# A change to a kernel

A Trainium2 kernel in raw Bass. Each change is traced through the code before it is run; then its result is given, and at the end why.

## The inputs

The reference program's inputs, by name, type and shape:

~~~text
x: float32 [64, 64, 1024]
itok_B_3_7: int32 [64]
itok_B_4_50: int32 [64]
L0_cond_A: float32 [8, 1024, 16]
L0_cond_B: float32 [8, 16, 1024]
L0_ffn_W_base: float32 [1024, 1024]
L0_ffn_b_base: float32 [1024]
L0_ffn_lora_A: float32 [16, 8, 1024]
L0_ffn_lora_B: float32 [16, 1024, 8]
L0_ffn_router_W: float32 [16, 1024]
L0_ffn_router_b: float32 [16]
L0_ffn_domain_prior: float32 [16]
L0_ffn_active: int32 [4]
L1_cond_A: float32 [64, 1024, 16]
L1_cond_B: float32 [64, 16, 1024]
L1_ffn_W: float32 [1024, 1024]
L1_ffn_b: float32 [1024]
L1_ffn_A: float32 [4, 8, 1024]
L1_ffn_Bm: float32 [4, 1024, 8]
L1_ffn_Wr: float32 [4, 1024]
~~~

## The kernel

This version passes the check below. Parts that the changes do not touch are left out, as marked.

~~~python
from contextlib import ExitStack
import concourse.bass as bass
from concourse import mybir
F32 = mybir.dt.float32
F32R = mybir.dt.float32r
BF16 = mybir.dt.bfloat16
I32 = mybir.dt.int32
ALU = mybir.AluOpType
ACT = mybir.ActivationFunctionType
AX = mybir.AxisListType
P = 128
D = 1024
KT = D // P
# ... lines 14 to 16 left out
GROUP = 8
STEPS = SEQS // GROUP
TOK = GROUP * LEN
HALF = TOK // 2
HSEQ = GROUP // 2
HR_ = HSEQ * RANK
ADAPT0 = 8
EXP = 4
ER = 8
LR = EXP * ER
FC = EXP * (ER + 1)
HC = P + LR + 2
CH = 4
KC = KT // CH
TT = TOK // P
SLOT = KT * RANK
PACK = KT * (2 * ER + 1) + 2
# ... lines 34 to 39 stand in the diff
L0ROWS = (slice(HR_, P), slice(0, HR_))
E0ROWS = (slice(HR_, HR_ + LR), slice(0, LR))
E1ROWS = (slice(HR_ + LR, P), slice(LR, 2 * LR))
def two_layer_adapter_lora(nc, x_in, id0_row, all_ids, a0, b0_tab, ab1_tab, w0, w1, exp0, exp0_rows,
                           exp1_in, exp1_rows, bias, identity, marks, out):
    with ExitStack() as ctx:
        def sb(name, shape, dt=F32):
            return ctx.enter_context(nc.sbuf_tensor(name, shape, dt))
        def split(name, shape):
            return sb(name + "_hi", shape, F32R), sb(name + "_lo", shape, F32R)
        def sem(name):
            return ctx.enter_context(nc.semaphore(name))
        def bank(name):
            return ctx.enter_context(nc.psum_tensor(name, [P, 512], F32))
        xraw = [sb(f"xraw{i}", [P, KT, TOK]) for i in range(2)]
        slots = [t[:, KC * i:KC * (i + 1), :].rearrange("p k t -> p (k t)") for t in xraw for i in range(CH)]
        xs = split("xs", [P, KT, HALF])
        abraw = sb("abraw", [P, GROUP, 2, SLOT])
# ... lines 58 to 64 stand in the diff
        k1 = split("k1", [P, TOK])
        k2 = split("k2", [P, TOK])
        c0s = split("c0s", [P, TOK])
        cm = sb("cm", [P, TOK])
        sel = sb("sel", [P, 2, P], F32R)
        hsb = sb("hsb", [P, 2, P])
# ... lines 71 to 79 stand in the diff
        ex = sb("ex", [P, TT, EXP])
        rs = sb("rs", [P, 2, TT])
        ident = sb("ident", [P, P])
        mark = sb("mark", [P, HALF + P], BF16)
        mask = mark[:, 0:HALF].rearrange("p (a t) -> p a t", a=1).to_broadcast([P, 2, HALF])
        adapter_of = mark[:, HALF:]
        idi = sb("idi", [P, 2, STEPS], I32)
        idf = sb("idf", [P, 2, STEPS])
        ids = sb("ids", [1, 2 * SEQS + EXP], I32)
        cb = sb("cb", [P, 2, EXP])
# ... lines 90 to 97 stand in the diff
        exp0_raw = lp[:, 0:EXP * PACK].rearrange("p (e n) -> p e n", e=EXP)
        exp0_zl = exp0_raw[:, :, 0:KT * (ER + 1)].rearrange("p e (k c) -> p e k c", k=KT)
        exp0_cols = exp0_raw[:, :, KT * (ER + 1):PACK - 2].rearrange("p e (k r) -> p e k r", k=KT)
# ... lines 101 to 112 stand in the diff
        w1_in = [sem(f"w1_in{i}") for i in range(WRING)]
        x_in_sem = [sem(f"x_in{i}") for i in range(CH)]
        gathered = sem("gathered")
        stored = [sem(f"stored{i}") for i in range(CH)]
# ... lines 117 to 124 stand in the diff
            sem(n) for n in ("f0_done", "f0_hi", "f0_lo", "bias_step", "ln_done"))
        x_hi, x_lo, x_lo_dve, x_used = (sem(n) for n in ("x_hi", "x_lo", "x_lo_dve", "x_used"))
        b_hi, b_lo, a_hi, a_lo = (sem(n) for n in ("b_hi", "b_lo", "a_hi", "a_lo"))
        cm_done, c0_hi, c0_lo, sel_built, sel_done = (
# ... lines 129 to 140 stand in the diff
            body(0, 0, False)
            with eng.Fori(0, (STEPS - 1 - apart) // 2) as turn:
                for u in range(2):
                    body(2 * turn + (u + 1), (u + 1) % 2, False)
            for g in range(STEPS - apart, STEPS):
                body(g, g % 2, g == STEPS - 1)
        def b_quarter(tensor, q):
            return tensor[:, :, q, :].rearrange("p k (b r) -> p b k r", b=HSEQ)
        def b_raw(q):
            seqs = slice(0, HSEQ) if q >= 2 else slice(HSEQ, GROUP)
            raw = abraw[:, seqs, 0, :] if q in (1, 2) else b0raw[:, seqs, :]
            return raw.rearrange("p b (k r) -> p b k r", k=KT)
        a_raw = abraw[:, :, 1, :].rearrange("p b (k r) -> p b k r", k=KT)
        def after_step(eng, signal, count):
            if not (isinstance(count, int) and count == 0):
                eng.wait_ge(signal, count)
        @block.sync
        def _(sp):
            def load_x(g, par, i):
                sp.dma_start(xraw[par][:, KC * i:KC * (i + 1), :],
                             x_in[bass.ds(g, 1), :, KC * i:KC * (i + 1), :]
                             .rearrange("a p k t -> p (a k) t")).then_inc(x_in_sem[i], 16)
            def pick(g):
                return [(sp.value_load(ids[0:1, bass.ds(g * GROUP + b, 1)], min_val=0, max_val=ADAPT0 - 1),
                         sp.value_load(ids[0:1, bass.ds(g * GROUP + (SEQS + b), 1)],
                                       min_val=0, max_val=SEQS - 1)) for b in range(GROUP)]
            def gather(picks, seqs):
                for b in seqs:
                    n0, n1 = picks[b]
                    sp.dma_start(b0raw[:, b, :],
                                 b0_tab[bass.ds(n0, 1)].rearrange("a p n -> p (a n)")).then_inc(gathered, 16)
                    sp.dma_start(abraw[:, b, :, :].rearrange("p a n -> p (a n)"),
                                 ab1_tab[bass.ds(n1, 1)].rearrange("a p n -> p (a n)")).then_inc(gathered, 16)
            def expert(e):
# ... lines 175 to 214 stand in the diff
            gather(picks, range(GROUP))
            for i in range(CH):
                if i == 0:
                    sp.wait_ge(w1_lo, KT)
                if i == CH - 1:
                    sp.wait_ge(rows_lo, 2)
                load_x(1, 1, i)
            def body(g, par, last):
                ahead = not (isinstance(g, int) and g >= STEPS - 2)
                if ahead:
                    picks = pick(g + 2)
                for i in range(CH):
                    sp.wait_ge(d_out, KT * g + KC * (i + 1))
                    sp.dma_start(out[bass.ds(g, 1), :, KC * i:KC * (i + 1), :]
                                 .rearrange("a p k t -> p (a k) t"),
                                 xraw[par][:, KC * i:KC * (i + 1), :]).then_inc(stored[i], 16)
                    if ahead:
                        if i == 0:
                            sp.wait_ge(a_lo, g + 2)
                        else:
                            sp.wait_ge(stored[i - 1], 16 * g + 16)
                            load_x(g + 2, par, i - 1)
                        gather(picks, range(2 * i, 2 * i + 2))
                if ahead:
                    sp.wait_ge(stored[CH - 1], 16 * g + 16)
                    load_x(g + 2, par, CH - 1)
            steps(sp, body, 3)
            for i in range(CH):
                sp.wait_ge(stored[i], 16 * STEPS)
        @block.tensor
        def _(pe):
            def product(acc, left, right, first=True, final=True):
                (lh, ll), (rh, rl) = left, right
# ... lines 248 to 258 stand in the diff
            ALL = slice(None)
            def project(g, half):
                if half == 0:
                    pe.wait_ge(b_lo, 4 * g + 4)
                    after_step(pe, cm_done, g)
                for kc in range(CH):
                    first_step = isinstance(g, int) and g == 0
                    if half == 0 or first_step:
                        pe.wait_ge(x_lo, (CH * half if first_step else 6 * g + 2) + kc + 1)
                    elif kc % 2 == 0:
                        pe.wait_ge(x_lo, 6 * g + 6 + kc // 2 + 1)
                    else:
                        pe.wait_ge(x_lo_dve, 2 * g + (kc // 2 - 1))
                    for k in range(KC * kc, KC * (kc + 1)):
                        cols = tuple(t[:, k, 2 - 2 * half:4 - 2 * half, :].rearrange("p a n -> p (a n)")
                                     for t in bst)
                        mm = product(ps_p[:, half * HALF:(half + 1) * HALF], cols, part(xs, ALL, k, ALL),
                                     k == 0, k == KT - 1)
                    mm.then_inc(x_used, 1)
            pe.wait_ge(a0_lo, 1)
            for k in range(KT):
# ... lines 280 to 287 stand in the diff
                             k == 0, k == KT - 1)
            mm.then_inc(f0_done, 1)
            pe.wait_ge(m0_copy, 2)
            pe.wait_ge(ident_in, 16)
            for k in range(KT):
                to = ps_d[2] if k < KT // 2 else ps_t
                mm = pe.transpose(to[:, (k % 4) * P:(k % 4 + 1) * P], m0f[:, k * P:(k + 1) * P], ident[:])
            mm.then_inc(m0t_done, 1)
            project(0, 0)
            project(0, 1)
            pe.wait_ge(m0t_lo, 2)
# ... lines 299 to 308 stand in the diff
                after_step(pe, c1_done, g)
                for half in range(2):
                    cols = slice(half * HALF, (half + 1) * HALF)
                    pe.matmul(ps_s[:, cols], sel[:, half, :], c0s[0][:, cols], start=True, stop=False,
                              skip_group_check=True)
# ... lines 314 to 331 stand in the diff
                        at = j * P + (j // 2) * HR_
                        mm = pe.transpose(ps_t[:, j * P:(j + 1) * P], lp[:, at:at + P], ident[:])
                    mm.then_inc(t_done, 1)
                pe.wait_ge(a_lo, g + 1)
                after_step(pe, d_out, KT * g)
                wide(0)
                pe.wait_ge(h_copied, g + 1)
                after_step(pe, l_lo, 4 * g)
                pe.transpose(ps_t[:, 0:P], hsb[:, 0, :], ident[:])
                pe.transpose(ps_t[:, P:2 * P], hsb[:, 1, :], ident[:]).then_inc(ht_done, 1)
                pe.wait_ge(k1_lo, g + 1)
                pe.wait_ge(f0_lo, 1)
# ... lines 344 to 356 stand in the diff
                    mm = product(ps_s[:, cols], part(hls, ALL, half, ALL), part(k2, ALL, cols), False, True)
                mm.then_inc(q_done, 1)
                if not last:
                    project(g + 1, 0)
                pe.wait_ge(c1_lo, 2 * g + 2)
                pe.wait_ge(f1_lo, 2 * g + 2)
                route(1, k2, f1s)
                if not last:
                    project(g + 1, 1)
                pe.wait_ge(l_done, 2 * g + 2)
                turn()
# ... lines 368 to 374 stand in the diff
                for m in range(KT):
                    if m >= 3:
                        pe.wait_ge(d_out, KT * g + m - 2)
                        from_layer0(m)
                    for half in range(2):
                        cols = slice(half * HALF, (half + 1) * HALF)
                        mm = product(ps_d[m % 3][:, cols], part(m1x, ALL, half, slice(m * P, (m + 1) * P)),
                                     part(k2, ALL, cols), False, True)
                    mm.then_inc(d_done, 1)
            steps(pe, body)
        @block.scalar
        def _(act):
            def copy(dst, src):
                return act.activation(dst, src, ACT.Copy)
            def split_x(g, par, half, chunks=range(CH)):
                n = 2 * g + half
                for i in chunks:
                    act.wait_ge(x_in_sem[i], 16 * g + 16)
                    if not (isinstance(n, int) and n == 0):
                        act.wait_ge(x_used, CH * n + (i + 1 - CH))
                    copy(xs[0][:, KC * i:KC * (i + 1), :],
                         xraw[par][:, KC * i:KC * (i + 1), half * HALF:(half + 1) * HALF]).then_inc(x_hi, 1)
            def split_b(g):
                act.wait_ge(gathered, 16 * 2 * GROUP * (g + 1))
                for q in QUARTERS:
                    copy(b_quarter(bst[0], q), b_raw(q)).then_inc(b_hi, 1)
            def split_a(g):
                act.wait_ge(gathered, 16 * 2 * GROUP * (g + 1))
                copy(a1s[0][:].rearrange("p k (b r) -> p b k r", b=GROUP), a_raw).then_inc(a_hi, 1)
            def c0_high(g):
                act.wait_ge(cm_done, g + 1)
                copy(c0s[0][:], cm[:]).then_inc(c0_hi, 1)
            act.wait_ge(a0_in, 16)
# ... lines 408 to 445 stand in the diff
                    c0_high(0)
            act.wait_ge(rows_in, 16 * (EXP + 1))
            for half in range(2):
                copy(m1x[0][L0ROWS[half], half, :], rows_raw[L0ROWS[0], :]).then_inc(rows_hi, 1)
            def body(g, par, last):
                act.wait_ge(h_sum, 2 * g + 2)
# ... lines 452 to 469 stand in the diff
                copy(hts[0][:], ps_t[:, 0:P]).then_inc(ht_hi, 1)
                for half in range(2):
                    rows = E0ROWS[half]
                    copy(hls[0][rows, half, :], ps_t[rows, P:2 * P]).then_inc(ht_hi, 1)
                softmax_exp(0)
# ... lines 475 to 486 stand in the diff
                    copy(k2[0][L1ROWS[half], cols], cm[L1ROWS[half], cols]).then_inc(c1_hi, 1)
                if not last:
                    split_x(g + 1, 1 - par, 1)
                softmax_exp(1)
                if not last:
                    split_a(g + 1)
                coef_high(1)
                if not last:
                    c0_high(g + 1)
            steps(act, body)
        @block.vector
        def _(dve):
            def low(dst, whole, high):
                return dve.tensor_tensor(dst, whole, high.bitcast(F32), ALU.subtract)
            def masked(g):
                dve.wait_ge(x_used, 2 * CH * (g + 1))
                dve.tensor_tensor(cm[:].rearrange("p (a t) -> p a t", a=2),
                                  ps_p[:].rearrange("p (a t) -> p a t", a=2), mask, ALU.mult).then_inc(cm_done, 1)
            def select(g):
                after_step(dve, sel_done, g)
                for half in range(2):
                    dve.tensor_scalar(sel[:, half, :], adapter_of, idf[:, half, bass.ds(g, 1)], None,
                                      ALU.is_equal).then_inc(sel_built, 1)
            def c0_low(g):
                dve.wait_ge(c0_hi, g + 1)
                low(c0s[1][:], cm[:], c0s[0][:]).then_inc(c0_lo, 1)
            def split_b(g):
                for n, q in enumerate(QUARTERS):
                    dve.wait_ge(b_hi, 4 * g + n + 1)
                    low(b_quarter(bst[1], q), b_raw(q), b_quarter(bst[0], q)).then_inc(b_lo, 1)
            def split_x_odd(g, par):
                for i in (1, 3):
# ... lines 519 to 525 stand in the diff
            dve.wait_ge(a0_hi, 1)
            low(a1s[1][:].rearrange("p k n -> p (k n)"), a0raw, a1s[0][:].rearrange("p k n -> p (k n)")
# ... lines 528 to 558 stand in the diff
            dve.memset(lp[:], 0.0).then_inc(init_done, 1)
            dve.wait_ge(marks_in, 32)
# ... lines 561 to 567 stand in the diff
                    select(0)
                    c0_low(0)
            dve.wait_ge(rows_hi, 2)
            for half in range(2):
                low(m1x[1][L0ROWS[half], half, :], rows_raw[L0ROWS[0], :], m1x[0][L0ROWS[0], 0, :]
                    ).then_inc(rows_lo, 1)
            dve.wait_ge(init_done, 2)
            def body(g, par, last):
                whole = hsb[:].rearrange("p a n -> p (a n)")
                dve.wait_ge(h_done, g + 1)
                for half in range(2):
                    dve.tensor_reduce(whole[L1ROWS[half], 0:HC],
                                      ps_h[L1ROWS[1 - half], 0:2 * HC].rearrange("p (a n) -> p n a", a=2),
# ... lines 581 to 609 stand in the diff
                    dve.tensor_reduce(rs[:, 0, :], ex[:], AX.X, ALU.add).then_inc(sm_step, 1)
                    dve.wait_ge(sm_step, at + 4)
                    dve.reciprocal(rs[:, 1, :], rs[:, 0, :]).then_inc(sm_step, 1)
                    dve.wait_ge(sm_step, at + 5)
                    dve.scalar_tensor_tensor(out=lg[:], in0=ex[:], scalar=2.0,
                                             in1=rs[:, 1, :].rearrange("p (j a) -> p j a", a=1)
                                             .to_broadcast([P, TT, EXP]),
                                             op0=ALU.mult, op1=ALU.mult).then_inc(alpha_done, 1)
# ... lines 618 to 624 stand in the diff
                dve.wait_ge(ht_hi, 3 * g + 3)
                low(hts[1][:], ps_t[:, 0:P], hts[0][:])
                for half in range(2):
                    rows = E0ROWS[half]
                    ins = low(hls[1][rows, half, :], ps_t[rows, P:2 * P], hls[0][rows, half, :])
                ins.then_inc(ht_lo, 1)
# ... lines 631 to 644 stand in the diff
                                         op0=ALU.add, op1=ALU.mult).then_inc(qm_done, 1)
                dve.wait_ge(qm_done, g + 1)
                dve.tensor_tensor(cm[:], cm[:], ps_s[:], ALU.add).then_inc(c1_done, 1)
                for half in range(2):
                    cols = slice(half * HALF, (half + 1) * HALF)
# ... lines 650 to 656 stand in the diff
                coef_low(1)
                if not last:
                    masked(g + 1)
                for m in range(KT):
                    dve.wait_ge(d_done, KT * g + m + 1)
                    dve.scalar_tensor_tensor(out=xraw[par][:, m, :], in0=ps_d[m % 3][:],
                                             scalar=bsum[:, m:m + 1], in1=xraw[par][:, m, :],
                                             op0=ALU.add, op1=ALU.add).then_inc(d_out, 1)
                    if not last and m == 1:
                        select(g + 1)
# ... lines 667 to 670 left out
        def _(pool):
            def low(dst, whole, high):
                return pool.tensor_tensor(dst, whole, high.bitcast(F32), ALU.subtract)
            def split_x(g, par, half, chunks):
                for i in chunks:
                    pool.wait_ge(x_hi, 2 * CH * g + CH * half + i + 1)
                    low(xs[1][:, KC * i:KC * (i + 1), :],
                        xraw[par][:, KC * i:KC * (i + 1), half * HALF:(half + 1) * HALF],
                        xs[0][:, KC * i:KC * (i + 1), :]).then_inc(x_lo, 1)
            def split_a(g):
                pool.wait_ge(a_hi, g + 1)
                low(a1s[1][:].rearrange("p k (b r) -> p b k r", b=GROUP), a_raw,
                    a1s[0][:].rearrange("p k (b r) -> p b k r", b=GROUP)).then_inc(a_lo, 1)
            split_x(0, 0, 0, range(CH))
            split_a(0)
            split_x(0, 0, 1, range(CH))
            def body(g, par, last):
                if not last:
                    split_x(g + 1, 1 - par, 0, range(CH))
# ... lines 690 to 692 left out
def kernel(x, itok_B_3_7, itok_B_4_50, L0_cond_A, L0_cond_B, L0_ffn_W_base, L0_ffn_b_base, L0_ffn_lora_A,
# ... lines 694 to 708 left out
    marks = np.concatenate([
# ... lines 710 to 712 left out
    row_ids = np.repeat(id0.reshape(STEPS, 2, HSEQ).transpose(1, 2, 0), RANK, axis=1)
    none = np.full_like(row_ids[0], -1)
    named = {
        "x_in": x.reshape(STEPS, TOK, KT, P).transpose(0, 3, 2, 1),
        "id0_row": np.stack([np.concatenate([none, row_ids[0]]), np.concatenate([row_ids[1], none])], axis=1),
# ... lines 718 to 723 left out
        "w0": W0.T.reshape(KT, P, D),
        "w1": W1.T.reshape(KT, P, D),
        "exp0": np.concatenate([
            tiles(np.concatenate([EA, RW[:, None, :]], axis=1)).transpose(0, 2, 3, 1).reshape(n_exp, P, -1),
            EB.reshape(n_exp, KT, P, ER).transpose(0, 2, 1, 3).reshape(n_exp, P, -1),
            np.repeat(np.stack([Rb, prior], axis=1)[:, None, :], P, axis=1)], axis=2),
        "exp0_rows": EB.transpose(0, 2, 1),
        "exp1_in": tiles(np.concatenate([LA, WR[:, None, :]], axis=1)).transpose(2, 3, 0, 1).reshape(P, -1),
        "exp1_rows": LB.transpose(0, 2, 1).reshape(LR, D),
        "bias": tiles(np.stack([b0, b1])).transpose(1, 0, 2),
        "identity": np.eye(P, dtype=np.float32),
        "marks": marks,
# ... lines 736 to 746 left out
    return y.transpose(0, 3, 2, 1).reshape(SEQS, LEN, D)
~~~

## The check

Each version is built for the chip and then run in the instruction-level simulator with its race detector on. The run must end, and the outputs must be finite and agree with the reference within bounds. A version can fail by a data race, a semaphore race, a deadlock, NaN or inf, wrong values, a read of memory that it has not written, or a refusal by the build. The simulator fills memory that was never written with NaN and refuses most reads of bytes that still belong to an earlier tile.

## Change 1, to the kernel above

~~~diff
--- before.py
+++ after.py
@@ -34,6 +34,10 @@
 SLOTS = 2 * CH
 SPARE = SLOTS - 1
 WRING = 3
+WIDE = D + FC
+WIDE_PARTS = ((slice(0, 384), 0), (slice(768, WIDE), 1), (slice(384, 768), 2))
+F_PART = 1
+F_AT = D - 768
 QUARTERS = (2, 3, 0, 1)
 EPS = 1e-12
 L1ROWS = (slice(0, HR_), slice(HR_, P))
@@ -58,7 +62,7 @@
         b0raw = sb("b0raw", [P, GROUP, SLOT])
         bst = split("bst", [P, KT, 4, HR_])
         a1s = split("a1s", [P, KT, GROUP * RANK])
-        w1s = split("w1s", [P, KT, D])
+        w1s = split("w1s", [P, KT, WIDE])
         m0s = split("m0s", [P, D])
         hr = sb("hr", [P, KT, 2, HC], F32R)
         m1x = split("m1x", [P, 2, D])
@@ -71,9 +75,8 @@
         hb = hsb[:, 1, LR:LR + 1]
         hts = tuple(t[:, 0:P] for t in c0s)
         hls = split("hls", [P, 2, P])
-        f0s = split("f0s", [P, FC])
-        f1s = split("f1s", [P, 2, FC])
-        exp1s = sb("exp1s", [P, KT, 2, FC], F32R)
+        f0s = sb("f0s", [P, 2, FC], F32R)
+        f1s = sb("f1s", [P, 2, 2, FC], F32R)
         lp = sb("lp", [P, TT * P + HR_])
         lg = sb("lg", [P, TT, EXP])
         mx = sb("mx", [P, TT])
@@ -90,8 +93,8 @@
         bia = sb("bia", [P, 2, KT])
         bsum = sb("bsum", [P, KT])
         hr_hi, hr_lo = hr[:, :, 0, :], hr[:, :, 1, :]
-        exp1_hi, exp1_lo = exp1s[:, :, 0, :], exp1s[:, :, 1, :]
-        f1f = hsb[:, 0, 0:FC]
+        exp1_hi, exp1_lo = (w[:, :, D:WIDE] for w in w1s)
+        zs = hsb[:].rearrange("p a n -> p (a n)")[:, 0:TT * FC].rearrange("p (j e c) -> p j e c", j=TT, e=EXP)
         a0raw = m0f = rows_raw = slots[SPARE]
         w0raw = [slots[k] if k < SPARE else slots[CH - 1] for k in range(KT)]
         w1raw = [slots[CH + k % WRING] for k in range(KT)]
@@ -101,12 +104,9 @@
         exp0_routerb, exp0_prior = exp0_raw[:, :, PACK - 2], exp0_raw[:, :, PACK - 1]
         exp0s = tuple(t[:, 0:KT * FC].rearrange("p (k c) -> p k c", c=FC) for t in c0s)
         exp1_raw = cm[:, 0:KT * FC].rearrange("p (k c) -> p k c", c=FC)
-        w0s = tuple(m[:] for m in m1x)
+        w0s = tuple(w[:, :, 0:D] for w in w1s)
         ps_p, ps_s, ps_z, ps_h, ps_t = (bank(n) for n in ("ps_p", "ps_s", "ps_z", "ps_h", "ps_t"))
         ps_d = [bank(f"ps_d{i}") for i in range(3)]
-        z_of = [ps_z[:, i * TT * FC:(i + 1) * TT * FC].rearrange("p (j e c) -> p j e c", j=TT, e=EXP)
-                for i in range(2)]
-        ps_f = ps_h[:, 2 * HC:2 * HC + 2 * FC]
         ids_in, ident_in, marks_in, exp0_in, exp1_sem, rows_in, a0_in = (
             sem(n) for n in ("ids_in", "ident_in", "marks_in", "exp0_in", "exp1_in", "rows_in", "a0_in"))
         w0_in = [sem(f"w0_in{i}") for i in range(KT)]
@@ -117,8 +117,8 @@
         init_done = sem("init_done")
         a0_hi, a0_lo, small_hi, small_lo, rows_hi, rows_lo = (
             sem(n) for n in ("a0_hi", "a0_lo", "small_hi", "small_lo", "rows_hi", "rows_lo"))
-        w0_hi, w0_lo, w0_used, w1_hi, w1_lo = (
-            sem(n) for n in ("w0_hi", "w0_lo", "w0_used", "w1_hi", "w1_lo"))
+        w0_hi, w0_lo, w1_hi, w1_lo = (
+            sem(n) for n in ("w0_hi", "w0_lo", "w1_hi", "w1_lo"))
         m0_done, m0_hi, m0_copy, m0_lo, m0t_done, m0t_hi, m0t_lo = (
             sem(n) for n in ("m0_done", "m0_hi", "m0_copy", "m0_lo", "m0t_done", "m0t_hi", "m0t_lo"))
         f0_done, f0_hi, f0_lo, bias_step, ln_done = (
@@ -129,12 +129,11 @@
             sem(n) for n in ("cm_done", "c0_hi", "c0_lo", "sel_built", "sel_done"))
         k1_hi, k1_lo, h_done, h_sum, h_copied, ht_done, ht_hi, ht_lo = (
             sem(n) for n in ("k1_hi", "k1_lo", "h_done", "h_sum", "h_copied", "ht_done", "ht_hi", "ht_lo"))
-        m1_done, m1_hi, m1_lo, f1_done, f1_sum, f1_hi, f1_lo = (
-            sem(n) for n in ("m1_done", "m1_hi", "m1_lo", "f1_done", "f1_sum", "f1_hi", "f1_lo"))
+        m1_done, m1_hi, m1_lo, f1_lo = (sem(n) for n in ("m1_done", "m1_hi", "m1_lo", "f1_lo"))
         z_done, sm_step, exp_done, alpha_done, l_done, t_done, l_hi, l_lo = (
             sem(n) for n in ("z_done", "sm_step", "exp_done", "alpha_done", "l_done", "t_done", "l_hi", "l_lo"))
-        q_done, qm_done, c1_done, c1_hi, c1_lo = (
-            sem(n) for n in ("q_done", "qm_done", "c1_done", "c1_hi", "c1_lo"))
+        z_sum, q_done, qm_done, c1_done, c1_hi, c1_lo = (
+            sem(n) for n in ("z_sum", "q_done", "qm_done", "c1_done", "c1_hi", "c1_lo"))
         d_done, d_out = sem("d_done"), sem("d_out")
         block = ctx.enter_context(nc.Block())
         def steps(eng, body, apart=1):
@@ -175,40 +174,40 @@
                 return sp.value_load(ids[0:1, 2 * SEQS + e:2 * SEQS + e + 1], min_val=0, max_val=15)
             sp.dma_start(ids[:], all_ids).then_inc(ids_in, 16)
             sp.dma_start(a0raw, a0).then_inc(a0_in, 16)
-            for k in range(KT):
-                if k == SPARE:
-                    sp.wait_ge(w0_lo, CH)
+            for k in range(SPARE):
                 sp.dma_start(w0raw[k], w0[k]).then_inc(w0_in[k], 16)
-                if k == 2:
-                    sp.wait_ge(ids_in, 16)
-                    experts = [expert(e) for e in range(EXP)]
-                    for e, n in enumerate(experts):
-                        sp.dma_start(exp0_raw[:, e, :], exp0[bass.ds(n, 1)].rearrange("a p n -> p (a n)")
-                                     ).then_inc(exp0_in, 16)
-                if k == 3:
-                    sp.dma_start(ident[:], identity).then_inc(ident_in, 16)
-                    sp.dma_start(exp1_raw.rearrange("p k c -> p (k c)"), exp1_in).then_inc(exp1_sem, 16)
-                    sp.dma_start(bia[:], bias).then_inc(exp1_sem, 16)
-                    picks = pick(0)
-                if k >= 4:
-                    gather(picks, range(2 * k - 8, 2 * k - 6))
-            for i in range(CH):
-                if i == CH - 1:
-                    sp.wait_ge(w0_lo, KT)
-                load_x(0, 0, i)
-                if i == 0:
-                    sp.dma_start(mark[:], marks).then_inc(marks_in, 16)
-                    sp.dma_start(idi[:], id0_row).then_inc(marks_in, 16)
+            sp.wait_ge(ids_in, 16)
+            experts = [expert(e) for e in range(EXP)]
+            for e, n in enumerate(experts):
+                sp.dma_start(exp0_raw[:, e, :], exp0[bass.ds(n, 1)].rearrange("a p n -> p (a n)")
+                             ).then_inc(exp0_in, 16)
+            picks = pick(0)
+            sp.wait_ge(w0_lo, CH)
+            sp.dma_start(w0raw[SPARE], w0[SPARE]).then_inc(w0_in[SPARE], 16)
+            sp.dma_start(ident[:], identity).then_inc(ident_in, 16)
+            gather(picks, range(HSEQ))
+            load_x(0, 0, 0)
+            gather(picks, range(HSEQ, GROUP))
+            load_x(0, 0, 1)
+            sp.dma_start(exp1_raw.rearrange("p k c -> p (k c)"), exp1_in).then_inc(exp1_sem, 16)
+            sp.dma_start(bia[:], bias).then_inc(exp1_sem, 16)
+            load_x(0, 0, 2)
+            sp.wait_ge(w0_lo, KT)
+            load_x(0, 0, CH - 1)
+            sp.dma_start(mark[:], marks).then_inc(marks_in, 16)
+            sp.dma_start(idi[:], id0_row).then_inc(marks_in, 16)
             for k in range(KT):
                 if k >= WRING:
                     sp.wait_ge(w1_lo, k - WRING + 1)
                 sp.dma_start(w1raw[k], w1[k]).then_inc(w1_in[k % WRING], 16)
-            sp.wait_ge(m0t_done, 1)
-            for e, n in enumerate(experts):
-                r0 = E0ROWS[0].start + e * ER
-                sp.dma_start(rows_raw[r0:r0 + ER, :],
-                             exp0_rows[bass.ds(n, 1)].rearrange("a r o -> (a r) o")).then_inc(rows_in, 16)
-            sp.dma_start(rows_raw[E1ROWS[0], :], exp1_rows).then_inc(rows_in, 16)
+                if k == 4:
+                    sp.wait_ge(m0t_done, 1)
+                    for e, n in enumerate(experts):
+                        r0 = E0ROWS[0].start + e * ER
+                        sp.dma_start(rows_raw[r0:r0 + ER, :],
+                                     exp0_rows[bass.ds(n, 1)].rearrange("a r o -> (a r) o")
+                                     ).then_inc(rows_in, 16)
+                    sp.dma_start(rows_raw[E1ROWS[0], :], exp1_rows).then_inc(rows_in, 16)
             picks = pick(1)
             sp.wait_ge(b_lo, 4)
             sp.wait_ge(a_lo, 1)
@@ -248,11 +247,11 @@
                 pe.matmul(acc, lh, rh, start=first, stop=False, skip_group_check=True)
                 pe.matmul(acc, lh, rl, start=False, stop=False, skip_group_check=True)
                 return pe.matmul(acc, ll, rh, start=False, stop=final, skip_group_check=True)
-            def stacked(acc, high, low, right, k):
+            def stacked(acc, high, low, right, first=True, final=True):
                 n = right.shape[-1]
-                pe.matmul(acc, high, right.rearrange("p a n -> p (a n)"), start=(k == 0), stop=False,
+                pe.matmul(acc, high, right.rearrange("p a n -> p (a n)"), start=first, stop=False,
                           skip_group_check=True)
-                return pe.matmul(acc[:, 0:n], low, right[:, 0, :], start=False, stop=(k == KT - 1),
+                return pe.matmul(acc[:, 0:n], low, right[:, 0, :], start=False, stop=final,
                                  skip_group_check=True)
             def part(pair, *index):
                 return tuple(t[index] for t in pair)
@@ -280,8 +279,8 @@
                 pe.wait_ge(w0_lo, k + 1)
                 for h in range(2):
                     mm = product(ps_d[h][:], part(a1s, ALL, k, ALL),
-                                 tuple(w[:, k % 2, h * 512:(h + 1) * 512] for w in w0s), k == 0, k == KT - 1)
-                mm.then_inc(w0_used, 1)
+                                 tuple(w[:, k, h * 512:(h + 1) * 512] for w in w0s), k == 0, k == KT - 1)
+            mm.then_inc(m0_done, 1)
             pe.wait_ge(small_lo, 1)
             for k in range(KT):
                 mm = product(ps_z[:, 0:FC], part(a1s, ALL, k, ALL), part(exp0s, ALL, k, ALL),
@@ -299,10 +298,11 @@
             pe.wait_ge(small_lo, 4)
             pe.wait_ge(init_done, 2)
             def body(g, par, last):
-                after_step(pe, f1_lo, 2 * g)
+                after_step(pe, h_sum, 2 * g)
                 for k in range(KT):
                     high, low = (t[:, k, 1:3, :].rearrange("p a n -> p (a n)") for t in bst)
-                    mm = stacked(ps_h[:, 0:2 * HC], high, low, hr[:, k, :, :], k)
+                    mm = stacked(ps_h[:, 0:2 * HC], high, low, hr[:, k, :, :],
+                                 k == 0, k == KT - 1)
                 mm.then_inc(h_done, 1)
                 pe.wait_ge(sel_built, 2 * g + 2)
                 pe.wait_ge(c0_lo, g + 1)
@@ -314,18 +314,19 @@
                     mm = pe.matmul(ps_s[:, cols], sel[:, half, :], c0s[1][:, cols], start=False, stop=True,
                                    skip_group_check=True)
                 mm.then_inc(sel_done, 1)
-                def wide(h):
+                def wide(n):
+                    cols, at = WIDE_PARTS[n]
                     for k in range(KT):
-                        if isinstance(g, int) and g == 0 and h == 0:
+                        if isinstance(g, int) and g == 0 and n == 0:
                             pe.wait_ge(w1_lo, k + 1)
-                        mm = product(ps_d[h][:], part(a1s, ALL, k, ALL),
-                                     part(w1s, ALL, k, slice(h * 512, (h + 1) * 512)), k == 0, k == KT - 1)
+                        mm = product(ps_d[at][:, 0:cols.stop - cols.start], part(a1s, ALL, k, ALL),
+                                     part(w1s, ALL, k, cols), k == 0, k == KT - 1)
                     mm.then_inc(m1_done, 1)
                 def route(layer, coefs, weights):
                     for j in range(TT):
-                        w = part(weights, ALL, j // 2, ALL) if layer else part(weights, ALL, ALL)
-                        at = layer * TT * FC + j * FC
-                        mm = product(ps_z[:, at:at + FC], part(coefs, ALL, slice(j * P, (j + 1) * P)), w)
+                        high, low = part(coefs, ALL, slice(j * P, (j + 1) * P))
+                        mm = stacked(ps_z[:, j * 2 * FC:(j + 1) * 2 * FC], high, low,
+                                     weights[:, j // 2, :, :] if layer else weights[:])
                     mm.then_inc(z_done, 1)
                 def turn():
                     for j in range(TT):
@@ -344,13 +345,11 @@
                 after_step(pe, l_done, 2 * g)
                 route(0, k1, f0s)
                 wide(1)
+                wide(2)
                 pe.wait_ge(l_done, 2 * g + 1)
                 pe.wait_ge(ht_lo, g + 1)
                 turn()
                 product(ps_s[:], part(hts, ALL, ALL), part(k1, ALL, ALL), True, False)
-                for k in range(KT):
-                    mm = stacked(ps_f, a1s[0][:, k, :], a1s[1][:, k, :], exp1s[:, k, :, :], k)
-                mm.then_inc(f1_done, 1)
                 pe.wait_ge(l_lo, 4 * g + 2)
                 for half in range(2):
                     cols = slice(half * HALF, (half + 1) * HALF)
@@ -368,7 +367,7 @@
                 def from_layer0(m):
                     product(ps_d[m % 3][:], part(m0s, ALL, slice(m * P, (m + 1) * P)), part(k1, ALL, ALL),
                             True, False)
-                pe.wait_ge(m1_lo, 4 * g + 4)
+                pe.wait_ge(m1_lo, 6 * g + 6)
                 for m in range(3):
                     from_layer0(m)
                 pe.wait_ge(l_lo, 4 * g + 4)
@@ -408,38 +407,36 @@
             copy(a1s[0][:].rearrange("p k n -> p (k n)"), a0raw).then_inc(a0_hi, 1)
             for k in range(KT):
                 act.wait_ge(w0_in[k], 16)
-                if k >= 2:
-                    act.wait_ge(w0_used, k - 1)
-                copy(w0s[0][:, k % 2, :], w0raw[k]).then_inc(w0_hi, 1)
-                if k == 4:
+                copy(w0s[0][:, k, :], w0raw[k]).then_inc(w0_hi, 1)
+                if k == 6:
                     act.wait_ge(exp0_in, 16 * EXP)
                     copy(exp0s[0].rearrange("p k (e c) -> p e k c", e=EXP), exp0_zl).then_inc(small_hi, 1)
                     copy(hr_hi[:, :, P:P + LR].rearrange("p k (e r) -> p e k r", e=EXP), exp0_cols
                          ).then_inc(small_hi, 1)
-                if k == 6:
-                    act.wait_ge(exp1_sem, 32)
-                    copy(exp1_hi, exp1_raw).then_inc(small_hi, 1)
-                    copy(hr_hi[:, :, P + LR:P + LR + 1], bia[:, 0, :].rearrange("p (k a) -> p k a", a=1)
-                         ).then_inc(small_hi, 1)
-            act.wait_ge(w0_used, KT)
+            act.wait_ge(bias_step, 1)
+            act.activation(cb[:, 1, :], cb[:, 0, :], ACT.Ln).then_inc(ln_done, 1)
+            act.activation(ex[:, 0, :], cb[:, 0, :], ACT.Exp)
+            act.wait_ge(m0_done, 1)
             act.wait_ge(a0_lo, 1)
             for h in range(2):
+                copy(m0f[:, h * 512:(h + 1) * 512], ps_d[h][:]).then_inc(m0_copy, 1)
                 copy(m0s[0][:, h * 512:(h + 1) * 512], ps_d[h][:]).then_inc(m0_hi, 1)
-                copy(m0f[:, h * 512:(h + 1) * 512], ps_d[h][:]).then_inc(m0_copy, 1)
             act.wait_ge(f0_done, 1)
-            copy(f0s[0][:], ps_z[:, 0:FC]).then_inc(f0_hi, 1)
+            copy(f0s[:, 0, :], ps_z[:, 0:FC]).then_inc(f0_hi, 1)
             split_b(0)
             act.wait_ge(m0t_done, 1)
             for h, src in enumerate((ps_d[2], ps_t)):
                 copy(hr_hi[:, 4 * h:4 * h + 4, 0:P], src[:].rearrange("p (k n) -> p k n", n=P)
                      ).then_inc(m0t_hi, 1)
             split_x(0, 0, 0)
+            act.wait_ge(exp1_sem, 32)
+            copy(exp1_hi, exp1_raw).then_inc(small_hi, 1)
+            copy(hr_hi[:, :, P + LR:P + LR + 1], bia[:, 0, :].rearrange("p (k a) -> p k a", a=1)
+                 ).then_inc(small_hi, 1)
             split_a(0)
-            act.wait_ge(bias_step, 2)
-            act.activation(cb[:, 1, :], cb[:, 0, :], ACT.Ln).then_inc(ln_done, 1)
             for k in range(KT):
                 act.wait_ge(w1_in[k % WRING], 16 * (k // WRING + 1))
-                copy(w1s[0][:, k, :], w1raw[k]).then_inc(w1_hi, 1)
+                copy(w1s[0][:, k, 0:D], w1raw[k]).then_inc(w1_hi, 1)
                 if k < CH:
                     split_x(0, 0, 1, [k])
                 if k == 5:
@@ -452,18 +449,22 @@
                 copy(hsb[:, 1, HR_:HR_ + LR], hsb[:, 1, 0:LR]).then_inc(h_copied, 1)
                 act.wait_ge(sel_done, g + 1)
                 copy(k1[0][:], ps_s[:]).then_inc(k1_hi, 1)
-                act.wait_ge(m1_done, 2 * g + 1)
-                def wide_high(h):
+                def wide_high(n):
+                    cols, at = WIDE_PARTS[n]
+                    width = min(cols.stop, D) - cols.start
+                    act.wait_ge(m1_done, 3 * g + n + 1)
                     for half in range(2):
-                        copy(m1x[0][L1ROWS[half], half, h * 512:(h + 1) * 512],
-                             ps_d[h][L1ROWS[half], :]).then_inc(m1_hi, 1)
+                        if n == F_PART:
+                            copy(f1s[L1ROWS[half], half, 0, :], ps_d[at][L1ROWS[half], F_AT:F_AT + FC])
+                        copy(m1x[0][L1ROWS[half], half, cols.start:cols.start + width],
+                             ps_d[at][L1ROWS[half], 0:width]).then_inc(m1_hi, 1)
                 def coef_high(layer):
                     act.wait_ge(t_done, 2 * g + layer + 1)
                     for half in range(2):
                         rows, cols = (E0ROWS, E1ROWS)[layer][half], slice(half * HALF, (half + 1) * HALF)
                         copy(k2[0][rows, cols], ps_t[rows, cols]).then_inc(l_hi, 1)
                 def softmax_exp(layer):
-                    act.wait_ge(sm_step, 10 * g + 5 * layer + 3)
+                    act.wait_ge(sm_step, 9 * g + 4 * layer + 3)
                     act.activation(ex[:], lg[:], ACT.Exp).then_inc(exp_done, 1)
                 wide_high(0)
                 act.wait_ge(ht_done, g + 1)
@@ -475,12 +476,9 @@
                 if not last:
                     split_b(g + 1)
                     split_x(g + 1, 1 - par, 0)
+                wide_high(1)
                 coef_high(0)
-                act.wait_ge(m1_done, 2 * g + 2)
-                wide_high(1)
-                act.wait_ge(f1_sum, g + 1)
-                for half in range(2):
-                    copy(f1s[0][L1ROWS[half], half, :], f1f[L1ROWS[half], :]).then_inc(f1_hi, 1)
+                wide_high(2)
                 act.wait_ge(c1_done, g + 1)
                 for half in range(2):
                     cols = slice(half * HALF, (half + 1) * HALF)
@@ -519,7 +517,7 @@
                     dve.wait_ge(x_hi, 2 * CH * g + CH + i + 1)
                     low(xs[1][:, KC * i:KC * (i + 1), :], xraw[par][:, KC * i:KC * (i + 1), HALF:],
                         xs[0][:, KC * i:KC * (i + 1), :]).then_inc(x_lo_dve, 1)
-            for t in (*hls, *f1s, *k2):
+            for t in (*hls, f1s, *k2):
                 dve.memset(t[:].bitcast(F32), 0.0)
             dve.memset(hr[:, :, :, HC - 1:HC].bitcast(F32), 0.0)
             dve.memset(hsb[:, 1, :], 0.0).then_inc(init_done, 1)
@@ -528,31 +526,30 @@
                 ).then_inc(a0_lo, 1)
             for k in range(KT):
                 dve.wait_ge(w0_hi, k + 1)
-                low(w0s[1][:, k % 2, :], w0raw[k], w0s[0][:, k % 2, :]).then_inc(w0_lo, 1)
-                if k == 4:
+                low(w0s[1][:, k, :], w0raw[k], w0s[0][:, k, :]).then_inc(w0_lo, 1)
+                if k == 6:
                     dve.wait_ge(small_hi, 2)
                     low(exp0s[1].rearrange("p k (e c) -> p e k c", e=EXP), exp0_zl,
                         exp0s[0].rearrange("p k (e c) -> p e k c", e=EXP)).then_inc(small_lo, 1)
                     low(hr_lo[:, :, P:P + LR].rearrange("p k (e r) -> p e k r", e=EXP), exp0_cols,
                         hr_hi[:, :, P:P + LR].rearrange("p k (e r) -> p e k r", e=EXP)).then_inc(small_lo, 1)
-                if k == 6:
-                    dve.wait_ge(small_hi, 4)
-                    low(exp1_lo, exp1_raw, exp1_hi).then_inc(small_lo, 1)
-                    low(hr_lo[:, :, P + LR:P + LR + 1], bia[:, 0, :].rearrange("p (k a) -> p k a", a=1),
-                        hr_hi[:, :, P + LR:P + LR + 1]).then_inc(small_lo, 1)
+                    dve.tensor_scalar(cb[:, 0, :], exp0_prior, EPS, None, ALU.add).then_inc(bias_step, 1)
             for h in range(2):
-                dve.wait_ge(m0_copy, h + 1)
+                dve.wait_ge(m0_hi, h + 1)
                 low(m0s[1][:, h * 512:(h + 1) * 512], ps_d[h][:], m0s[0][:, h * 512:(h + 1) * 512]
                     ).then_inc(m0_lo, 1)
-            dve.tensor_tensor(bsum[:], bia[:, 0, :], bia[:, 1, :], ALU.add).then_inc(bias_step, 1)
-            dve.tensor_scalar(cb[:, 0, :], exp0_prior, EPS, None, ALU.add).then_inc(bias_step, 1)
             dve.wait_ge(f0_hi, 1)
-            low(f0s[1][:], ps_z[:, 0:FC], f0s[0][:]).then_inc(f0_lo, 1)
+            low(f0s[:, 1, :], ps_z[:, 0:FC], f0s[:, 0, :]).then_inc(f0_lo, 1)
             split_b(0)
             for h, src in enumerate((ps_d[2], ps_t)):
                 dve.wait_ge(m0t_hi, h + 1)
                 low(hr_lo[:, 4 * h:4 * h + 4, 0:P], src[:].rearrange("p (k n) -> p k n", n=P),
                     hr_hi[:, 4 * h:4 * h + 4, 0:P]).then_inc(m0t_lo, 1)
+            dve.wait_ge(small_hi, 4)
+            low(exp1_lo, exp1_raw, exp1_hi).then_inc(small_lo, 1)
+            low(hr_lo[:, :, P + LR:P + LR + 1], bia[:, 0, :].rearrange("p (k a) -> p k a", a=1),
+                hr_hi[:, :, P + LR:P + LR + 1]).then_inc(small_lo, 1)
+            dve.tensor_tensor(bsum[:], bia[:, 0, :], bia[:, 1, :], ALU.add).then_inc(bias_step, 1)
             dve.wait_ge(ln_done, 1)
             dve.tensor_tensor(cb[:, 0, :], cb[:, 1, :], exp0_routerb, ALU.add).then_inc(bias_step, 1)
             dve.wait_ge(bias_step, 3)
@@ -561,7 +558,7 @@
             dve.tensor_copy(idf[:], idi[:]).then_inc(bias_step, 1)
             for k in range(KT):
                 dve.wait_ge(w1_hi, k + 1)
-                low(w1s[1][:, k, :], w1raw[k], w1s[0][:, k, :]).then_inc(w1_lo, 1)
+                low(w1s[1][:, k, 0:D], w1raw[k], w1s[0][:, k, 0:D]).then_inc(w1_lo, 1)
                 if k == 5:
                     dve.wait_ge(bias_step, 4)
                     masked(0)
@@ -581,29 +578,38 @@
                                       AX.X, ALU.add).then_inc(h_sum, 1)
                 dve.wait_ge(k1_hi, g + 1)
                 low(k1[1][:], ps_s[:], k1[0][:]).then_inc(k1_lo, 1)
-                def wide_low(h):
+                def wide_low(n):
+                    cols, at = WIDE_PARTS[n]
+                    width = min(cols.stop, D) - cols.start
+                    to = slice(cols.start, cols.start + width)
                     for half in range(2):
-                        dve.wait_ge(m1_hi, 4 * g + 2 * h + half + 1)
-                        low(m1x[1][L1ROWS[half], half, h * 512:(h + 1) * 512], ps_d[h][L1ROWS[half], :],
-                            m1x[0][L1ROWS[half], half, h * 512:(h + 1) * 512]).then_inc(m1_lo, 1)
+                        dve.wait_ge(m1_hi, 6 * g + 2 * n + half + 1)
+                        low(m1x[1][L1ROWS[half], half, to], ps_d[at][L1ROWS[half], 0:width],
+                            m1x[0][L1ROWS[half], half, to]).then_inc(m1_lo, 1)
+                        if n == F_PART:
+                            low(f1s[L1ROWS[half], half, 1, :], ps_d[at][L1ROWS[half], F_AT:F_AT + FC],
+                                f1s[L1ROWS[half], half, 0, :]).then_inc(f1_lo, 1)
                 def coef_low(layer):
                     for half in range(2):
                         rows, cols = (E0ROWS, E1ROWS)[layer][half], slice(half * HALF, (half + 1) * HALF)
                         dve.wait_ge(l_hi, 4 * g + 2 * layer + half + 1)
                         low(k2[1][rows, cols], ps_t[rows, cols], k2[0][rows, cols]).then_inc(l_lo, 1)
                 def softmax(layer):
-                    z = z_of[layer]
-                    at = 10 * g + 5 * layer
+                    at = 9 * g + (4 if layer else 0)
                     dve.wait_ge(z_done, 2 * g + layer + 1)
+                    dve.tensor_reduce(zs, ps_z[:, 0:TT * 2 * FC].rearrange("p (j a e c) -> p j e c a", j=TT,
+                                                                           a=2, e=EXP),
+                                      AX.X, ALU.add).then_inc(z_sum, 1)
+                    dve.wait_ge(z_sum, 2 * g + layer + 1)
+                    logits = zs[:, :, :, ER]
                     if layer == 0:
-                        dve.tensor_tensor(lg[:], z[:, :, :, ER],
-                                          cb[:, 0:1, :].to_broadcast([P, TT, EXP]), ALU.add).then_inc(sm_step, 1)
-                    else:
-                        dve.tensor_copy(lg[:], z[:, :, :, ER]).then_inc(sm_step, 1)
-                    dve.wait_ge(sm_step, at + 1)
-                    dve.tensor_reduce(mx[:], lg[:], AX.X, ALU.max).then_inc(sm_step, 1)
+                        dve.tensor_tensor(lg[:], logits, cb[:, 0:1, :].to_broadcast([P, TT, EXP]), ALU.add
+                                          ).then_inc(sm_step, 1)
+                        dve.wait_ge(sm_step, at + 1)
+                        logits = lg[:]
+                    dve.tensor_reduce(mx[:], logits, AX.X, ALU.max).then_inc(sm_step, 1)
                     dve.wait_ge(sm_step, at + 2)
-                    dve.tensor_tensor(lg[:], lg[:],
+                    dve.tensor_tensor(lg[:], logits,
                                       mx[:].rearrange("p (j a) -> p j a", a=1).to_broadcast([P, TT, EXP]),
                                       ALU.subtract).then_inc(sm_step, 1)
                     dve.wait_ge(exp_done, 2 * g + layer + 1)
@@ -618,7 +624,7 @@
                     dve.wait_ge(alpha_done, 2 * g + layer + 1)
                     to = lp[:, HR_:HR_ + TT * P].rearrange("p (j e r) -> p j e r", j=TT, r=ER)[
                         :, :, layer * EXP:(layer + 1) * EXP, :]
-                    dve.tensor_tensor(to, z[:, :, :, 0:ER],
+                    dve.tensor_tensor(to, zs[:, :, :, 0:ER],
                                       lg[:].rearrange("p j (e a) -> p j e a", a=1)
                                       .to_broadcast([P, TT, EXP, ER]), ALU.mult).then_inc(l_done, 1)
                 wide_low(0)
@@ -631,14 +637,8 @@
                 softmax(0)
                 if not last:
                     split_b(g + 1)
+                wide_low(1)
                 coef_low(0)
-                dve.wait_ge(f1_done, g + 1)
-                dve.tensor_reduce(f1f, ps_f.rearrange("p (a n) -> p n a", a=2), AX.X, ALU.add
-                                  ).then_inc(f1_sum, 1)
-                for half in range(2):
-                    dve.wait_ge(f1_hi, 2 * g + half + 1)
-                    low(f1s[1][L1ROWS[half], half, :], f1f[L1ROWS[half], :], f1s[0][L1ROWS[half], half, :]
-                        ).then_inc(f1_lo, 1)
                 dve.wait_ge(q_done, g + 1)
                 q = ps_s[:].rearrange("p (a t) -> p a t", a=2)
                 dve.scalar_tensor_tensor(out=q, in0=q, scalar=hb, in1=mask,
@@ -650,7 +650,7 @@
                     dve.wait_ge(c1_hi, 2 * g + half + 1)
                     low(k2[1][L1ROWS[half], cols], cm[L1ROWS[half], cols], k2[0][L1ROWS[half], cols]
                         ).then_inc(c1_lo, 1)
-                wide_low(1)
+                wide_low(2)
                 if not last:
                     split_x_odd(g + 1, 1 - par)
                 softmax(1)
~~~

### Trace

1. Hunks in order.
   - Constants WIDE, WIDE_PARTS, F_PART and F_AT are added.
   - `w1s` widens to WIDE. `f0s`/`f1s` become stacked, `exp1s` moves into `w1s[:, :, D:WIDE]`, `zs` aliases `hsb`, and `w0s` aliases `w1s` instead of `m1x`. `z_of` and `ps_f` go.
   - Semaphores: `w0_used`, `f1_done`, `f1_sum` and `f1_hi` go; `z_sum` is added.
   - SP: the prologue is reordered, and the row loads move inside the w1 loop.
   - PE: `stacked` takes first/final, `m0_done` is incremented, there are three `wide` parts, `route` is stacked in ps_z, and ps_h waits `h_sum`.
   - ACT and DVE: new prologue order, `wide_high`/`wide_low` by part, `bias_step` reordered, `sm_step` 9 per step.

2. Shapes. E0ROWS and E1ROWS give HR_+2·LR = 128 with LR = 32, so HR_ = 64. FC = 36, HC = 162, WIDE = 1060. The ps_p view against the mask gives TOK = 512 and TT = 4. The parts are 384 columns, 292 and 384, each under 512 fp32, so one bank each. In part 1, expert columns start at 1024-768 = 256 = F_AT and end at 292. m1x width there is min(1060,1024)-768 = 256. The three parts cover 0 to 1024 once. The `w1s` growth of 2·8·36·4 = 2304 bytes equals the removed `exp1s`; f0s and f1s keep their size.

3. Does w0 in `w1s` get overwritten by w1 too early? ACT's w1 copies come after `act.wait_ge(m0_done, 1)`, which PE raises on its last w0 product. DVE's w1 lows wait `w1_hi`. The expert columns lie above D, disjoint from w0. Closed.

4. Raw slots. w0[0..6] fill slots 0..6 and a0 fills slot 7. w0[7] goes to slot 3 after `w0_lo` 4. `load_x(0,0,0..2)` overwrites slots 0..2 after the same wait; chunk 3 follows `w0_lo` 8, as do w1's slots 4..6. w1[3] waits `w1_lo` 1 and w1[7] waits 5. The rows overwrite slot 7 after `m0t_done`, so the transposes have read m0f. ACT wrote m0f after `a0_lo`. Closed.

5. Can SP's wait for `m0t_done` at k == 4 hang? PE needs w0, a0, `small_lo` 1, `m0_copy` 2 and `ident_in`, all fed earlier by SP. ACT then needs gathered 256, x chunks 0..3 and exp1_sem 32, issued before w1. DVE needs `small_hi` 4 from ACT before `split_a(0)`, then `ln_done` and marks_in 32. ACT and DVE therefore reach the w1 loop without any w1 tile. PE's `project(0,1)` gets its x from that loop, ahead of PE's `small_lo` 4, and Pool's order (x half 0, a, x half 1) matches ACT's. No cycle.

6. Experts 0: lp is filled by exp0_in, ACT reads at k == 6 after waiting 64, DVE after `small_hi` 2. `bias_step` now counts prior add 1, bsum 2, router add 3, idf 4; waits of 1, 3 and 4 fit. bsum reads bia after `small_hi` 4, which follows exp1_sem 32.

7. The new `act.activation(ex[:, 0, :], cb[:, 0, :], ACT.Exp)` carries no increment, and DVE later overwrites cb[:, 0, :] after `ln_done`, raised before this Exp. Is that a race? Between them DVE waits `m0_hi`, `f0_hi`, `m0t_hi` and `small_hi` 4, all raised by ACT instructions after the Exp. The Trainium skill's PSUM page calls ScalarE's queue strict FIFO, and increments attached to an instruction fire on its completion. Ordered through `small_hi`.

8. m0 evacuation: ACT copies m0f, then m0s with `m0_hi`; DVE waits `m0_hi` h+1, so both ACT reads of ps_d[h] are over before DVE reads that bank. While ACT is on bank 1, DVE is on bank 0. PE's transposes write ps_d[2] and ps_t.

9. `zs` covers hsb flat columns 0..143. `hb` is column 128+32 = 160, so it survives until the q instruction. PE's hsb transposes precede route(0), whose `z_done` DVE awaits; ACT's column copy preceded the transposes by `h_copied`. The next step's `h_sum` reductions rewrite 0..161 on all rows; columns from 162 are untouched by zs. The last zs read is by DVE itself, in the instruction that raises `l_done`; PE's turn() waits for that, ACT's coef_high(1) for `t_done`, and DVE's coef_low(1) for `l_hi`, so DVE knows its read complete. Closed.

10. ps_z. Each j occupies 72 columns, 288 in total. `stacked` starts over 72, then adds low·high to the first 36; the next j's start clears bits of a finished group only. The sum over a gives hi·hi + lo·hi + hi·lo. Layer 1 overwrites layer 0: PE waits `c1_lo`, which DVE raises after softmax(0). Next step's route(0) waits `l_done` 2g. The reduce view has four free dimensions j,e,c,a; e and c are contiguous with each other, and the SBUF page names a 4-D operand layout, so nothing printed refuses it. Only one PSUM input.

11. sm_step. Layer 0, g = 0: add 1, max 2, subtract 3, sum 4, reciprocal 5. Layer 1, at = 4: max 6, subtract 7, sum 8, reciprocal 9. DVE waits 6, 8, 9 and ACT waits 4+3 = 7. At g = 1 layer 0 starts from 9 and layer 1's `at` is 13; the last step repeats the pattern. z_sum waits 2g+layer+1 match one increment per call.

12. Wide parts. m1_done rises 3 per step; ACT waits 3g+n+1. m1_hi and m1_lo rise 6; DVE waits 6g+2n+half+1, PE waits 6g+6. For n = 1, ACT copies f1s before the m1x copy that increments `m1_hi`, so DVE's f1 low sees it. Does DVE collide with ACT in ps_d[1]? DVE half 0 reads rows 0..63 while ACT half 1 reads 64..127, different quadrants. DVE's f1 low increments `f1_lo`, not m1_lo, but the later 6g+6 low follows it in the same FIFO. f1_lo is 2 per step, matching 2g+2. Rewriting f1s next step follows wide(1), after the previous route(1).

13. First use of banks: ps_d[2] at g = 0 follows `m0t_lo` 2; later steps follow `d_out` 8g before wide(0). ps_h is now read only by the reductions, two `h_sum` per step, matching 2g. hsb, f1s and k2 zeros are covered by `init_done`. m1x rows: L0ROWS from the row loads and L1ROWS from the parts fill everything.

14. Body deadlock: DVE's wide_low(1) needs only ACT's wide_high(1), fed by PE before its `l_done` wait. ACT's wide_high(2) needs wide(2), issued without a further wait. coef_low(0) then feeds `l_lo` 4g+2, and q, c1, `f1_lo` and route(1) proceed. split_a(g+1) follows layer 1's exp, hence after wide(2) has read a1s.

15. No fault stands. The riskiest new access is `zs` over hsb, closed by `dve.wait_ge(z_done, 2 * g + layer + 1)` and the column of `hb`; a smaller doubt is the builder's view of the four-dimension reduce. The forecast is a pass.

Verdict before the run: it passes the check (chance of passing: 87 in 100).

### Result

The version passed the check.

## Why change 1 passed

A near version failed with a data race:

~~~text
PsumBankConflict: PSUM bank conflict (core 0): DVE READ(ps_d1) and the earlier Activation READ(ps_d1) both use PSUM bank 6, partitions 0-31, and nothing orders them: the earlier instruction is Activation instruction #64 and engine DVE is only synchronized with Activation instructions through #63.
Prior Instruction I-3354 : ACT Activation out=[dt.float32r@f1s_set:[[144, 64], [1, 36]]] in=[dt.float32@ps_d1_set+256:[[512, 64], [1, 36]], 0, 1, 0] func=ActivationFunctionType.Copy  update:S[f1_hi]++1
[cut]
~~~

From that version to this one:

~~~diff
--- before.py
+++ after.py
@@ -130,6 +130,5 @@
         k1_hi, k1_lo, h_done, h_sum, h_copied, ht_done, ht_hi, ht_lo = (
             sem(n) for n in ("k1_hi", "k1_lo", "h_done", "h_sum", "h_copied", "ht_done", "ht_hi", "ht_lo"))
-        m1_done, m1_hi, m1_lo, f1_hi, f1_lo = (
-            sem(n) for n in ("m1_done", "m1_hi", "m1_lo", "f1_hi", "f1_lo"))
+        m1_done, m1_hi, m1_lo, f1_lo = (sem(n) for n in ("m1_done", "m1_hi", "m1_lo", "f1_lo"))
         z_done, sm_step, exp_done, alpha_done, l_done, t_done, l_hi, l_lo = (
             sem(n) for n in ("z_done", "sm_step", "exp_done", "alpha_done", "l_done", "t_done", "l_hi", "l_lo"))
@@ -456,9 +455,8 @@
                     act.wait_ge(m1_done, 3 * g + n + 1)
                     for half in range(2):
+                        if n == F_PART:
+                            copy(f1s[L1ROWS[half], half, 0, :], ps_d[at][L1ROWS[half], F_AT:F_AT + FC])
                         copy(m1x[0][L1ROWS[half], half, cols.start:cols.start + width],
                              ps_d[at][L1ROWS[half], 0:width]).then_inc(m1_hi, 1)
-                        if n == F_PART:
-                            copy(f1s[L1ROWS[half], half, 0, :], ps_d[at][L1ROWS[half], F_AT:F_AT + FC]
-                                 ).then_inc(f1_hi, 1)
                 def coef_high(layer):
                     act.wait_ge(t_done, 2 * g + layer + 1)
@@ -590,5 +588,4 @@
                             m1x[0][L1ROWS[half], half, to]).then_inc(m1_lo, 1)
                         if n == F_PART:
-                            dve.wait_ge(f1_hi, 2 * g + half + 1)
                             low(f1s[L1ROWS[half], half, 1, :], ps_d[at][L1ROWS[half], F_AT:F_AT + FC],
                                 f1s[L1ROWS[half], half, 0, :]).then_inc(f1_lo, 1)
~~~

The tightest place is bank `ps_d[1]` in part 1. There ACT makes two reads per half, one into `f1s` and one into `m1x`, and DVE reads the same rows of the same bank for its lows. DVE's first low waits only for `m1_hi`.

In this version `copy(f1s[L1ROWS[half], half, 0, :], ...)` is issued first, and the `m1x` copy that follows carries `.then_inc(m1_hi, 1)`. ScalarE's queue is strict FIFO (Trainium skill, PSUM page), so `m1_hi` implies that both ACT reads of that half are over.

The near version incremented `m1_hi` on the `m1x` copy and read the bank once more for `f1s` afterwards, with `f1_hi`. The message names that later copy (`out=...f1s_set`, `update:S[f1_hi]++1`) as ACT #64, with DVE synchronized only through #63. The `f1_hi` wait stood in front of DVE's second low and would have synchronized DVE through #64, so the conflicting DVE read is the `m1x` low, although its own line is cut. The `f1s_set` operand shows no offset within the row, where half 1 would add 72 elements, so the copy is half 0's. Half 0 covers rows 0 to 63, and the message's "partitions 0-31" is their first quadrant.

The deciding rule is in the message and on the PSUM page: two engines must be ordered by bank and quadrant, reads against reads included. That page reports errors and wrong data for ScalarE-read against VectorE-read on trn2; neither version has a chip run here.

The other half's ACT reads may overlap DVE's, but in different quadrants.

The trace in hindsight. The forecast was right. Step 12 decided it: it saw the `f1s` copy placed before the `m1x` copy that raises `m1_hi`. It used this for the data in `f1s` and tested the bank only across halves, never stating that the same order keeps ACT's second read of a half clear of DVE's first low.

Step 12 is right in "DVE half 0 reads rows 0..63 while ACT half 1 reads 64..127": `L1ROWS = (slice(0, HR_), slice(HR_, P))` gives half 0 rows 0 to 63 and half 1 rows 64 to 127. The quadrants differ.

The pass settles step 10's doubt about the builder accepting the `zs` reduce, and step 7's about the unsignalled Exp, for build and simulator only.

To carry over. When one PSUM bank is evacuated by several copies on one engine and another engine then reads it, check that what the reader waits for shows the last copy from those rows complete (for instance an increment on that copy, or on a later compute instruction or drain of that engine), even if both engines only read.
